# A change to a kernel

A Trainium2 kernel in Tile for eight cores. Each change is traced through the code before it is run; then its result is given, and at the end why.

## The inputs

From the reference program:

~~~python
kernel_name = 'mk_perceiver_d1_seqx_r8_e53472'
~~~

The reference program's inputs, by name, type and shape, before any split over the cores:

~~~text
x: bfloat16 [32, 64, 128]
ctx_1024: bfloat16 [32, 1601, 128]
L0_xattn_Wq: bfloat16 [128, 128]
L0_xattn_bq: bfloat16 [128]
L0_xattn_Wk: bfloat16 [128, 128]
L0_xattn_bk: bfloat16 [128]
L0_xattn_Wv: bfloat16 [128, 128]
L0_xattn_bv: bfloat16 [128]
L0_xattn_Wo: bfloat16 [128, 128]
L0_attn_w_qkv: bfloat16 [128, 384]
L0_attn_b_qkv: bfloat16 [384]
L0_attn_a_q: bfloat16 [8, 16]
L0_attn_b_q: bfloat16 [16, 8]
L0_attn_a_v: bfloat16 [8, 16]
L0_attn_b_v: bfloat16 [16, 8]
L0_attn_w_proj: bfloat16 [128, 128]
L0_attn_b_proj: bfloat16 [128]
L0_ffn_gate_w: bfloat16 [8, 128]
L0_ffn_w1: bfloat16 [8, 512, 128]
L0_ffn_w2: bfloat16 [8, 128, 512]
L0_ffn_w3: bfloat16 [8, 512, 128]
~~~

## The kernel

This version passes the check below.

~~~python
import concourse.bass as bass
from concourse import mybir
from concourse.kernels.custom_comms.mesh import tile_mesh_allgather_device
F32 = mybir.dt.float32
BF = mybir.dt.bfloat16
AF = mybir.ActivationFunctionType
ALU = mybir.AluOpType
AX = mybir.AxisListType
B, N, E, H, M = 4, 64, 128, 16, 1601
SCALE = 8 ** -0.5
SHIFT = -60.0
KAPQ, KAPK = 6.5, 8.0
SHARD = ("core_a", "core_b", "hbm")
def input_shard_spec():
    return {"x": (SHARD, None, None), "ctx_1024": (SHARD, None, None)}
def bc(ap, axis, n):
    return ap.unsqueeze(axis).broadcast_to([*ap.shape[:axis], n, *ap.shape[axis:]])
class K:
    def __init__(self, tc, ins, outs):
        self.tc, self.nc, self.ins, self.outs = tc, tc.nc, ins, outs
        self.uid = 0
    def sb(self, shape, dt, name, tag=None, bufs=None):
        kw = {}
        if bufs:
            kw["bufs"] = bufs
        return self.pool.tile(shape, dt, name=name, tag=tag or name, **kw)
    def pkv(self, shape, dt=F32):
        return self.psk.tile(shape, dt, name="pk", tag="pk")
    def pm(self, shape, dt=F32, g=0):
        if g:
            return self.pss.tile(shape, dt, name="s", tag="s")
        return self.psm.tile(shape, dt, name="pm", tag="pm")
    def load(self):
        nc, ins = self.nc, self.ins
        nc.scalar.preload_act_table_set("exp_and_others")
        self.ctxT = [self.sb([128, M], BF, f"ctxT{b}") for b in range(B)]
        self.xin = self.sb([128, 2, E], BF, "xin")
        self.wnat = self.sb([128, 4, E], BF, "wnat")
        self.rowsA = self.sb([5, E], BF, "rowsA")
        self.rowsB = self.sb([12, E], BF, "rowsB")
        self.wqkv = self.sb([128, 384], BF, "wqkv")
        self.wproj = self.sb([128, E], BF, "wproj")
        self.bproj = self.sb([1, E], BF, "bproj")
        self.w1T = self.sb([128, 4096], BF, "w1T")
        self.w3T = self.sb([128, 4096], BF, "w3T")
        self.w2T = self.sb([128, 4, 1024], BF, "w2T")
        def ctx(b, lo, hi):
            nc.sync.dma_start_transpose(out=self.ctxT[b][:, lo:hi], in_=ins["ctx_1024"][b][lo:hi, :])
        def wl(q, i, k):
            q.dma_start(out=self.wnat[:, i, :], in_=ins["L0_xattn_" + k][:, :])
        nc.scalar.dma_start(out=self.xin[:], in_=ins["x"].rearrange("(g b) n d -> (b n) g d", b=2))
        ctx(0, 0, 512)
        wl(nc.scalar, 0, "Wk")
        wl(nc.scalar, 1, "Wq")
        wl(nc.scalar, 2, "Wv")
        ctx(0, 512, 1600)
        nc.sync.dma_start(out=self.rowsA[0:4, :], in_=ins["ctx_1024"][:, 1600, :])
        for b in range(1, B):
            ctx(b, 0, 1600)
        nc.sync.dma_start_transpose(out=self.w1T[:], in_=ins["L0_ffn_w1"].rearrange("e h d -> (e h) d"))
        nc.sync.dma_start_transpose(out=self.w3T[:], in_=ins["L0_ffn_w3"].rearrange("e h d -> (e h) d"))
        nc.sync.dma_start_transpose(out=self.w2T[:], in_=ins["L0_ffn_w2"].rearrange("e d h -> (e d) h"))
        self.consts0()
    def load2(self):
        nc, ins = self.nc, self.ins
        g = nc.gpsimd
        row = lambda n, lo, hi, at: g.dma_start(out=self.rowsB[at : at + (hi - lo) // 128, :], in_=ins[n][lo:hi].rearrange("(o d) -> o d", d=128))
        g.dma_start(out=self.wnat[:, 3, :], in_=ins["L0_xattn_Wo"][:, :])
        row("L0_xattn_bv", 0, 128, 0)
        row("L0_attn_b_qkv", 0, 384, 1)
        g.dma_start(out=self.rowsB[4:12, :], in_=ins["L0_ffn_gate_w"][:, :])
        g.dma_start(out=self.wqkv[:], in_=ins["L0_attn_w_qkv"][:, :])
        g.dma_start(out=self.wproj[:], in_=ins["L0_attn_w_proj"][:, :])
        g.dma_start(out=self.bproj[:], in_=ins["L0_attn_b_proj"].rearrange("(o d) -> o d", o=1))
        self.lora = {}
        for k in ("q", "v"):
            a = self.sb([8, 16], BF, "la" + k)
            b_ = self.sb([16, 8], BF, "lb" + k)
            g.dma_start(out=a[:], in_=ins["L0_attn_a_" + k][:, :])
            g.dma_start(out=b_[:], in_=ins["L0_attn_b_" + k][:, :])
            self.lora[k] = (a, b_)
    def consts0(self):
        g = self.nc.gpsimd
        g.dma_start(out=self.rowsA[4:5, :], in_=self.ins["L0_xattn_bq"].rearrange("(o d) -> o d", o=1))
        self.half = self.sb([128, 1], F32, "half")
        g.memset(self.half[:], -0.5)
        self.ident = self.sb([128, 128], BF, "ident")
        g.memset(self.ident[:], 0.0)
        g.affine_select(out=self.ident[:], in_=self.ident[:], pattern=[[-1, 128]], base=0, channel_multiplier=1, compare_op=ALU.not_equal, fill=1.0)
        m16 = self.sb([128, 16], BF, "m16")
        g.memset(m16[:], 1.0)
        g.affine_select(out=m16[:], in_=m16[:], pattern=[[-8, 16]], base=0, channel_multiplier=1, compare_op=ALU.is_ge, fill=0.0)
        g.affine_select(out=m16[:], in_=m16[:], pattern=[[8, 16]], base=7, channel_multiplier=-1, compare_op=ALU.is_ge, fill=0.0)
        self.m16 = m16
    def consts1(self):
        v = self.nc.vector
        self.vaug = [self.sb([128, 13, 8, 17], BF, f"vaug{b}") for b in range(B)]
        self.v2aug = [self.sb([128, 8, 17], BF, f"v2aug{b}") for b in range(2)]
        for t in self.vaug:
            v.memset(t[:, :, :, 16:17], 1.0)
        for t in self.v2aug:
            v.memset(t[:, :, 16:17], 1.0)
        self.ones = self.sb([1, 128], BF, "ones")
        v.memset(self.ones[:], 1.0)
    def masks(self):
        nc = self.nc
        m16 = self.m16
        self.mask8 = self.sb([128, 8], BF, "mask8")
        nc.vector.tensor_add(self.mask8[:], m16[:, 0:8], m16[:, 8:16])
        self.par = self.sb([128, 2], F32, "par")
        nc.vector.tensor_reduce(out=self.par[:], in_=m16[:].rearrange("p (a b) -> p b a", b=2), axis=AX.X, op=ALU.add)
    def prep_w(self, i):
        nc = self.nc
        ps = self.pm([128, E], BF)
        nc.tensor.transpose(ps[:], self.wnat[:, i, :], self.ident[:])
        nc.vector.tensor_copy(self.wT[:, i, :], ps[:])
    def prep_rows(self):
        nc = self.nc
        ps = self.pm([128, 5], BF)
        nc.tensor.transpose(ps[:], self.rowsA[:], self.ident[0:5, 0:5])
        self.colsA = self.sb([128, 5], BF, "colsA")
        nc.vector.tensor_copy(self.colsA[:], ps[:])
        self.bqf0 = self.sb([128, 1], F32, "bqf0")
        nc.vector.tensor_copy(self.bqf0[:], self.colsA[:, 4:5])
    def prep2(self):
        nc = self.nc
        self.prep_w(3)
        yield
        ps = self.pm([128, 12], BF)
        nc.tensor.transpose(ps[:], self.rowsB[:], self.ident[0:12, 0:12])
        self.cols = self.sb([128, 12], BF, "cols")
        nc.vector.tensor_copy(self.cols[:], ps[:])
        self.gateT = self.cols[:, 4:12]
        self.wo2 = self.sb([128, 2, E], BF, "wo2")
        self.wp2 = self.sb([128, 2, E], BF, "wp2")
        for hh in range(2):
            nc.vector.tensor_scalar(out=self.wo2[:, hh, :], in0=self.wT[:, 3, :], scalar1=self.par[:, hh : hh + 1], scalar2=None, op0=ALU.mult)
            nc.vector.tensor_scalar(out=self.wp2[:, hh, :], in0=self.wproj[:], scalar1=self.par[:, hh : hh + 1], scalar2=None, op0=ALU.mult)
        yield
        i8 = self.ident[0:8, 0:8]
        r8 = self.sb([8, 16, 8], BF, "r8")
        nc.vector.tensor_copy(r8[:], bc(i8, 1, 16))
        self.wqv = self.sb([128, 2, E], BF, "wqv")
        self.bqv = self.sb([128, 2], BF, "bqv")
        self.bqf = self.sb([128, 2], F32, "bqf")
        for i, k in enumerate(("q", "v")):
            a, b_ = self.lora[k]
            bt = self.sb([16, 16, 8], BF, "bt" + k)
            nc.vector.tensor_copy(bt[:], bc(b_[:], 1, 16))
            yield
            ps = self.pm([16, 128])
            nc.tensor.matmul(ps[:], a[:], r8[:].rearrange("p a b -> p (a b)"), start=True, stop=True)
            aT = self.sb([16, 128], BF, "aT" + k)
            nc.vector.tensor_scalar(out=aT[:], in0=ps[:], scalar1=2.0, scalar2=None, op0=ALU.mult)
            yield
            ps2 = self.pm([128, 128])
            nc.tensor.matmul(ps2[:], aT[:], bt[:].rearrange("p a b -> p (a b)"), start=True, stop=True)
            m = self.sb([128, 16, 8], F32, "bdf" + k)
            nc.vector.tensor_tensor(out=m[:], in0=ps2[:].rearrange("p (a b) -> p a b", b=8), in1=bc(self.m16[:], 2, 8), op=ALU.mult)
            mb = self.sb([128, 128], BF, "bdm" + k)
            nc.vector.tensor_add(mb[:], m[:].rearrange("p a b -> p (a b)"), self.ident[:])
            wsl = self.wqkv[:, 0:128] if k == "q" else self.wqkv[:, 256:384]
            yield
            ps3 = self.pm([128, 128], BF)
            nc.tensor.transpose(ps3[:], wsl, self.ident[:])
            wt = self.sb([128, 128], BF, "wt" + k)
            nc.vector.tensor_copy(wt[:], ps3[:])
            yield
            ps4 = self.pm([128, 130])
            nc.tensor.matmul(ps4[:, 0:128], wt[:], mb[:], start=True, stop=True)
            nc.tensor.matmul(ps4[:, 128:129], mb[:], self.cols[:, 1 + 2 * i : 2 + 2 * i], start=True, stop=True)
            nc.vector.tensor_copy(self.wqv[:, i, :], ps4[:, 0:128])
            nc.vector.tensor_copy(self.bqv[:, i : i + 1], ps4[:, 128:129])
            nc.vector.tensor_copy(self.bqf[:, i : i + 1], ps4[:, 128:129])
            yield
        ps = self.pm([128, 2, E])
        nc.tensor.matmul(ps[:, 0, :], self.cols[:, 0:1].broadcast_to([128, 128]), self.wT[:, 3, :], start=True, stop=True)
        nc.tensor.matmul(ps[:, 1, :], self.bqv[:, 1:2].broadcast_to([128, 128]), self.wproj[:], start=True, stop=False)
        nc.tensor.matmul(ps[:, 1, :], self.ones[:], self.bproj[:], start=False, stop=True)
        self.crow = self.sb([128, 2, E], F32, "crow")
        nc.vector.tensor_copy(self.crow[:], ps[:])
        self.xc = self.sb([128, 2, E], F32, "xc")
        nc.gpsimd.tensor_tensor(self.xc[:], self.xin[:], bc(self.crow[:, 0, :], 1, 2), ALU.add)
        yield
    def layernorm(self, x, tag, g=0):
        nc = self.nc
        st = self.sb([128, 6], F32, "st" + tag, bufs=2)
        mv = self.sb([128, 2], F32, "mv" + tag, bufs=2)
        nc.vector.bn_stats(st[:], x)
        nc.vector.bn_aggr(mv[:], st[:])
        ve = self.sb([128, 1], F32, "ve" + tag, bufs=2)
        nc.vector.tensor_scalar(out=ve[:], in0=mv[:, 1:2], scalar1=1e-5, scalar2=None, op0=ALU.add)
        rs = self.sb([128, 1], F32, "rs" + tag, bufs=2)
        nc.gpsimd.tensor_tensor(rs[:], ve[:], self.half[:], ALU.pow)
        yield
        if tag != "a" and g == 0:
            yield
        xn = self.sb([128, E], BF, "xn" + tag, bufs=2)
        nc.vector.tensor_scalar(out=xn[:], in0=x, scalar1=mv[:, 0:1], scalar2=rs[:, 0:1], op0=ALU.subtract, op1=ALU.mult)
        yield
        ps = self.pm([128, 128], BF, g)
        nc.tensor.transpose(ps[:], xn[:], self.ident[:])
        t = self.sb([128, 128], BF, "tp" + tag, bufs=2)
        nc.vector.tensor_copy(t[:], ps[:])
        yield
        return t
    def clampq(self, qps, bias, tag):
        nc = self.nc
        qc = self.sb([128, 128], BF, "qc" + tag, bufs=2)
        nc.vector.tensor_scalar(out=qc[:], in0=qps, scalar1=bias, scalar2=KAPQ, op0=ALU.add, op1=ALU.min)
        nc.vector.tensor_scalar(out=qc[:], in0=qc[:], scalar1=-KAPQ, scalar2=None, op0=ALU.max)
        return qc
    def blockdiag(self, qc, bp, eng, tag, mask):
        nh = mask.shape[1]
        bd = self.sb([128, nh, 64], BF, f"bd{tag}{bp}", bufs=2)
        q = qc[:, bp * 64 : bp * 64 + 64]
        for h0 in range(0, nh, 8):
            self.last_pool = eng.tensor_tensor(out=bd[:, h0 : h0 + 8], in0=bc(q, 1, 8), in1=bc(mask[:, h0 : h0 + 8], 2, 64), op=ALU.mult)
        return bd
    def q_pair(self, g):
        nc = self.nc
        xnT = yield from self.layernorm(self.xin[:, g, :], "a")
        ps = self.pm([128, 128])
        nc.tensor.matmul(ps[:], self.wT[:, 1, :], xnT[:], start=True, stop=True)
        qc = self.clampq(ps[:], self.bqf0[:], "a")
        yield
        if g == 0:
            self.bds[0] = self.blockdiag(qc, 0, nc.vector, "a", self.mask8)
            yield
        else:
            self.bds[2] = self.blockdiag(qc, 0, nc.gpsimd, "a", self.mask8)
        self.bds[2 * g + 1] = self.blockdiag(qc, 1, nc.gpsimd, "a", self.mask8)
    def kmat(self, b, c0):
        lo, hi = c0 * 128, min(M, c0 * 128 + 512)
        ps = self.pkv([128, 512])
        self.nc.tensor.matmul(ps[:, : hi - lo], self.wT[:, 0, :], self.ctxT[b][:, lo:hi], start=True, stop=True)
        return ps
    def kevac(self, b, c0, ps):
        lo, hi = c0 * 128, min(M, c0 * 128 + 512)
        if b not in self.kt:
            self.kt[b] = self.sb([128, M], BF, f"kt{b}")
        self.nc.vector.tensor_scalar(out=self.kt[b][:, lo:hi], in0=ps[:, : hi - lo], scalar1=KAPK, scalar2=-KAPK, op0=ALU.min, op1=ALU.max)
    def kv(self, b):
        nc = self.nc
        for c0 in range(0, 13, 4):
            lo, hi = c0 * 128, min(M, c0 * 128 + 512)
            if c0 == 8:
                nc.vector.tensor_copy(self.ctxT[b][:, 1600:1601], self.colsA[:, b : b + 1])
            if b + c0 > 0:
                self.kevac(b, c0, self.kmat(b, c0))
                yield
            ps = self.pkv([128, 4, 8, 16])
            nch = min(4, 13 - c0)
            for j in range(nch):
                k0, k1 = (c0 + j) * 128, min(M, (c0 + j) * 128 + 128)
                nc.tensor.matmul(ps[: k1 - k0, j].rearrange("p a b -> p (a b)"), self.ctxT[b][:, k0:k1], self.wT[:, 2, :], start=True, stop=True)
            kp = 128 if nch == 4 else 65
            nc.vector.tensor_copy(self.vaug[b][:kp, c0 : c0 + nch, :, 0:16], ps[:kp, :nch])
            yield
    def scores(self, b, c):
        nc = self.nc
        k0, k1 = c * 128, min(M, c * 128 + 128)
        kp = k1 - k0
        bdf = self.bds[b][:].rearrange("p a n -> p (a n)")
        s = self.pss.tile([128, 1024], F32, name="s", tag="s")
        for i in range(2):
            nc.tensor.matmul(s[:kp, i * 512 : i * 512 + 512], self.kt[b][64 * i : 64 * i + 64, k0:k1], bdf[64 * i : 64 * i + 64, :], start=True, stop=True)
        return s, kp, (b, c)
    def exp(self, s, kp, _):
        p = self.sb([128, 1024], BF, "p", bufs=6)
        self.nc.scalar.activation(p[:kp, :], s[:kp, :], AF.Exp, scale=SCALE, bias=SHIFT)
        return p
    def av(self, b, c, kp, p):
        if c == 0:
            self.po[b] = self.pso.tile([128, 8, 32], F32, name="po", tag="po")
        po = self.po[b]
        v = self.vaug[b][:kp, c].rearrange("p a b -> p (a b)")
        for hp in range(8):
            n = min(32, 136 - 17 * hp)
            self.nc.tensor.matmul(po[:, hp, 0:n], p[:kp, hp * 128 : hp * 128 + 128], v[:, 17 * hp : 17 * hp + n], start=(c == 0 and hp == 0), stop=(c == 12 and hp == 7), skip_group_check=True)
    def normalise1(self, po, tag):
        nc = self.nc
        rd = self.sb([128, 8], F32, "rd" + tag, bufs=2)
        nc.vector.reciprocal(rd[:], po[:, :, 16])
        on = self.sb([128, 8, 16], BF, "on" + tag, bufs=2)
        nc.vector.tensor_tensor(out=on[:], in0=po[:, :, 0:16], in1=bc(rd[:], 2, 16), op=ALU.mult)
        return on
    def normalise2(self, on, tag, g=0):
        nc = self.nc
        ps = self.pkv([128, 128], BF) if tag == "x" else self.pm([128, 128], BF, g)
        nc.tensor.transpose(ps[:], on[:].rearrange("p a b -> p (a b)"), self.ident[:])
        t = self.sb([128, 128], BF, "ot" + tag, bufs=2)
        nc.vector.tensor_copy(t[:], ps[:])
        return t
    def project(self, ots, w2, g):
        nc = self.nc
        ps = self.pm([128, 128], F32, g)
        for bp in range(2):
            for hh in range(2):
                nc.tensor.matmul(ps[64 * bp : 64 * bp + 64, :], ots[bp][:, hh * 64 : hh * 64 + 64], w2[:, hh, :], start=(hh == 0), stop=(hh == 1))
        return ps
    def self_scores(self, kc, bd):
        s = self.pss.tile([128, 1024], F32, name="s", tag="s")
        for i in range(2):
            for bp in range(2):
                self.nc.tensor.matmul(s[64 * bp : 64 * bp + 64, i * 512 : i * 512 + 512], kc[64 * i : 64 * i + 64, bp * 64 : bp * 64 + 64], bd[bp][64 * i : 64 * i + 64].rearrange("p a n -> p (a n)"), start=True, stop=True)
        return s
    def tail(self, g):
        nc = self.nc
        ps = self.project([self.ots[2 * g], self.ots[2 * g + 1]], self.wo2, g)
        x1 = self.sb([128, E], F32, "x1", bufs=2)
        nc.vector.tensor_add(x1[:], ps[:], self.xc[:, g, :])
        xnT = yield from self.layernorm(x1[:], "b", g)
        x1c = self.sb([128, E], F32, "x1c", bufs=2)
        nc.gpsimd.tensor_tensor(x1c[:], x1[:], self.crow[:, 1, :], ALU.add)
        ps = self.pm([128, 3, 128], F32, g)
        nc.tensor.matmul(ps[:, 0, :], self.wqv[:, 0, :], xnT[:], start=True, stop=True)
        nc.tensor.matmul(ps[:, 1, :], self.wqkv[:, 128:256], xnT[:], start=True, stop=True)
        nc.tensor.matmul(ps[:, 2, :], xnT[:], self.wqv[:, 1, :], start=True, stop=True)
        kc = self.sb([128, 128], BF, "kc", bufs=2)
        nc.vector.tensor_scalar(out=kc[:], in0=ps[:, 1, :], scalar1=KAPK, scalar2=-KAPK, op0=ALU.min, op1=ALU.max)
        qc = self.clampq(ps[:, 0, :], self.bqf[:, 0:1], "b")
        bd = [self.blockdiag(qc, 1, nc.gpsimd, "b", self.mask8)]
        self.hold = self.hold or self.last_pool.ins
        bd.insert(0, self.blockdiag(qc, 0, nc.vector, "b", self.mask8))
        va = self.v2aug[g]
        nc.vector.tensor_copy(va[:, :, 0:16], ps[:, 2, :].rearrange("p (a b) -> p a b", b=16))
        yield
        if g == 0:
            yield
            yield
        if g == 0:
            self.extra = (kc, bd)
            while self.extra is not None:
                yield
            p = self.p2
            yield
        else:
            sc = self.self_scores(kc, bd)
            p = self.sb([128, 1024], BF, "p", bufs=6)
            for i in range(2):
                self.last_exp = nc.scalar.activation(p[:, i * 512 : i * 512 + 512], sc[:, i * 512 : i * 512 + 512], AF.Exp, scale=SCALE, bias=SHIFT)
        ons = []
        for bp in range(2):
            po = self.pm([128, 8, 17], F32, g)
            for hp in range(8):
                nc.tensor.matmul(po[:, hp, :], p[64 * bp : 64 * bp + 64, hp * 128 : hp * 128 + 128], va[64 * bp : 64 * bp + 64, hp, :], start=(hp == 0), stop=(hp == 7), skip_group_check=True)
            ons.append(self.normalise1(po, "b"))
            yield
        ots = []
        for bp in range(2):
            ots.append(self.normalise2(ons[bp], "b", g))
        yield
        ps = self.project(ots, self.wp2, g)
        x2 = self.sb([128, E], F32, "x2", bufs=2)
        nc.vector.tensor_add(x2[:], ps[:], x1c[:])
        xT = yield from self.layernorm(x2[:], "c", g)
        ps = self.pm([128, 8], F32, g)
        nc.tensor.matmul(ps[:], xT[:], self.gateT, start=True, stop=True)
        sc = self.sb([128, 8], F32, "sc", bufs=2)
        nc.vector.tensor_copy(sc[:], ps[:])
        top = self.sb([128, 8], F32, "top", bufs=2)
        nc.vector.max(top[:], sc[:])
        mid = self.sb([128, 1], F32, "mid", bufs=2)
        nc.vector.tensor_scalar(out=mid[:], in0=top[:, 0:1], scalar1=top[:, 1:2], scalar2=-0.5, op0=ALU.add, op1=ALU.mult)
        yield
        ex = self.sb([128, 8], F32, "ex", bufs=2)
        nc.scalar.activation(ex[:], sc[:], AF.Tanh, bias=mid[:, 0:1])
        em = self.sb([128, 8], F32, "em", bufs=2)
        nc.vector.tensor_scalar(out=em[:], in0=sc[:], scalar1=top[:, 1:2], scalar2=0.5, op0=ALU.is_ge, op1=ALU.mult)
        yield
        cw = self.sb([128, 16], F32, "cw", bufs=2)
        nc.vector.scalar_tensor_tensor(out=cw[:, 0:8], in0=ex[:], scalar=1.0, in1=em[:], op0=ALU.add, op1=ALU.mult)
        if g == 0:
            nc.vector.tensor_scalar(out=cw[:, 8:16], in0=cw[:, 0:8], scalar1=0.5, scalar2=None, op0=ALU.mult)
        self.moe_in[g] = (x2, xT, cw)
        yield
    def up(self, g, e, cs, dst):
        for w, t in zip((self.w1T, self.w3T), dst):
            for i, c in enumerate(cs):
                self.nc.tensor.matmul(t[:, i * 128 : i * 128 + 128], w[:, e * 512 + c * 128 : e * 512 + c * 128 + 128], self.moe_in[g][1][:], start=True, stop=True)
    def moe_part(self, g, e, cs, a, b, tanh):
        nc = self.nc
        n = 128 * len(cs)
        self.up(g, e, cs, (a, b))
        u = self.sb([128, n], BF, f"u{n}", bufs=4)
        h = self.sb([128, n], BF, f"h{n}", bufs=6)
        if tanh:
            th = self.sb([128, n], BF, f"th{n}", bufs=3)
            nc.scalar.activation(th[:], a, AF.Tanh, scale=0.5)
            nc.vector.scalar_tensor_tensor(out=u[:], in0=th[:], scalar=1.0, in1=a, op0=ALU.add, op1=ALU.mult)
        else:
            i = nc.scalar.activation(u[:], a, AF.Silu)
            self.tc.add_manual_dep(i.ins, self.last_exp.ins.name, mybir.DependencyInfo(mybir.DependencyClass.NoSync, mybir.DependencyReason.DATA), reason="silu's table follows exp's")
        nc.vector.tensor_tensor(out=h[:], in0=u[:], in1=b, op=ALU.mult)
        return [h[:, c * 128 : c * 128 + 128] for c in range(len(cs))]
    def moe_down(self, g, e, hs, tanh):
        nc = self.nc
        py = self.pm([128, 128])
        for c in range(4):
            nc.tensor.matmul(py[:], hs[c], self.w2T[:, c, e * 128 : e * 128 + 128], start=(c == 0), stop=(c == 3))
        x2, _, cw = self.moe_in[g]
        src = x2 if e == 0 else self.acc[g]
        dst = self.sb([128, E], F32, "acc", bufs=4) if e < 7 else None
        nc.vector.scalar_tensor_tensor(out=(dst[:] if dst else self.res[:, g, :]), in0=py[:], scalar=cw[:, 8 * tanh + e : 8 * tanh + e + 1], in1=src[:], op0=ALU.mult, op1=ALU.add)
        self.acc[g] = dst
    def moe0(self):
        for e in range(8):
            tanh = int(e < 3)
            hs = []
            for k in range(2):
                t = self.pkv([128, 2, 256])
                hs += self.moe_part(0, e, (2 * k, 2 * k + 1), t[:, 0], t[:, 1], tanh)
            self.moe_down(0, e, hs, tanh)
    def moe1(self):
        for e in range(8):
            t = self.pss.tile([128, 1024], F32, name="s", tag="s")
            self.moe_down(1, e, self.moe_part(1, e, range(4), t[:, 0:512], t[:, 512:1024], 0), 0)
    def finish_batch(self, b):
        on = self.normalise1(self.po[b], "x")
        yield
        self.ots[b] = self.normalise2(on, "x")
        self.done.add(b)
        yield
    def run(self):
        tc, nc = self.tc, self.nc
        with tc.sbuf_pool(name="sb", bufs=1) as self.pool, tc.psum_pool(name="pss", bufs=2) as self.pss, tc.psum_pool(name="pso", bufs=1) as self.pso, tc.psum_pool(name="psk", bufs=2) as self.psk, tc.psum_pool(name="psm", bufs=1) as self.psm:
            self.res = self.sb([128, 2, E], BF, "res")
            self.every = [self.sb([128, 8, E], BF, f"every{g}") for g in range(2)]
            self.wT = self.sb([128, 4, E], BF, "wT")
            self.hold = None
            self.kt, self.po, self.ots, self.bds, self.moe_in, self.acc = {}, {}, {}, {}, {}, {}
            with tc.manual_schedule():
                self.body()
            tc.hold_ready_signals([list(range(8))], self.hold)
            self.end()
            for g in range(2):
                tile_mesh_allgather_device(tc, self.every[g][:], self.res[:, g, :], "R p f -> S p R f", replica_groups=[list(range(8))])
                nc.sync.dma_start(out=self.outs[0].rearrange("(r g b) n d -> (b n) g r d", g=2, b=2)[:, g], in_=self.every[g][:])
    def body(self):
        self.load()
        self.consts1()
        self.masks()
        q0 = self.q_pair(0)
        next(q0)
        self.load2()
        self.prep_w(0)
        kvg = (x for b in range(B) for x in self.kv(b))
        kvn = 1
        kps = self.kmat(0, 0)
        next(q0)
        self.kevac(0, 0, kps)
        self.prep_w(1)
        next(q0)
        self.prep_rows()
        next(q0)
        next(q0)
        self.prep_w(2)
        self.done = set()
        self.xrun = False
        def fillers():
            for _ in q0:
                yield
            yield
            yield from self.q_pair(1)
            yield from self.prep2()
            while 1 not in self.done:
                yield
            yield from self.tail(0)
        fg = fillers()
        self.extra = None
        chunks = [(b, c) for b in range(B) for c in range(13)]
        s = self.scores(*chunks[0])
        pend = []
        urgent = None
        t = 0
        while s is not None:
            p = self.exp(*s)
            if s[2] is None:
                self.p2, self.extra, self.xrun = p, None, False
            else:
                pend.append((*s[2], s[1], p))
            if self.extra and not self.xrun:
                self.xrun = True
                s = (self.self_scores(*self.extra), 128, None)
            else:
                t += 1
                s = self.scores(*chunks[t]) if t < len(chunks) else None
            next(fg, None)
            n = 0
            while len(pend) > 1 and n < 2 and not (urgent and pend[0][1] == 0):
                a = pend.pop(0)
                self.av(*a)
                n += 1
                if a[1] == 12:
                    urgent = self.finish_batch(a[0])
                    next(urgent)
                    break
            else:
                if urgent:
                    next(urgent)
                    urgent = None
            if kvn < min(32, (t + 5) * 8 / 13):
                next(kvg)
                kvn += 1
        for a in pend:
            self.av(*a)
        self.fg = fg
    def end(self):
        for _ in self.finish_batch(3):
            pass
        for _ in self.tail(1):
            pass
        for _ in self.fg:
            pass
        self.moe0()
        self.moe1()
def kernel(tc, ins, outs):
    K(tc, ins, outs).run()
~~~

## The check

Each version is built for the chip and then run in the instruction-level simulator with its race detector on. The run must end, and the outputs must be finite and agree with the reference within bounds. A version can fail by a data race, a semaphore race, a deadlock, NaN or inf, wrong values, a read of memory that it has not written, or a refusal by the build. The simulator fills memory that was never written with NaN and refuses most reads of bytes that still belong to an earlier tile. Tile gives a tile its slot at its first write; tiles of one tag take their slots in the order in which the code first writes them, while other ready work may be reordered; a deadlock over slots is found when the kernel is built.

## Change 1, to the kernel above

~~~diff
--- before.py
+++ after.py
@@ -10,6 +10,7 @@
 SCALE = 8 ** -0.5
 SHIFT = -60.0
 KAPQ, KAPK = 6.5, 8.0
+GROUPS = ((0, 1), (2,), (3,))
 SHARD = ("core_a", "core_b", "hbm")
 def input_shard_spec():
     return {"x": (SHARD, None, None), "ctx_1024": (SHARD, None, None)}
@@ -27,7 +28,7 @@
     def pkv(self, shape, dt=F32):
         return self.psk.tile(shape, dt, name="pk", tag="pk")
     def pm(self, shape, dt=F32, g=0):
-        if g:
+        if g == 2:
             return self.pss.tile(shape, dt, name="s", tag="s")
         return self.psm.tile(shape, dt, name="pm", tag="pm")
     def load(self):
@@ -50,6 +51,7 @@
             q.dma_start(out=self.wnat[:, i, :], in_=ins["L0_xattn_" + k][:, :])
         nc.scalar.dma_start(out=self.xin[:], in_=ins["x"].rearrange("(g b) n d -> (b n) g d", b=2))
         ctx(0, 0, 512)
+        self.xr = self.sb([64, 2, E], BF, "xr")
         wl(nc.scalar, 0, "Wk")
         wl(nc.scalar, 1, "Wq")
         wl(nc.scalar, 2, "Wv")
@@ -65,6 +67,7 @@
         nc, ins = self.nc, self.ins
         g = nc.gpsimd
         row = lambda n, lo, hi, at: g.dma_start(out=self.rowsB[at : at + (hi - lo) // 128, :], in_=ins[n][lo:hi].rearrange("(o d) -> o d", d=128))
+        g.dma_start(out=self.xr[:], in_=ins["x"][2:4].rearrange("b n d -> n b d"))
         g.dma_start(out=self.wnat[:, 3, :], in_=ins["L0_xattn_Wo"][:, :])
         row("L0_xattn_bv", 0, 128, 0)
         row("L0_attn_b_qkv", 0, 384, 1)
@@ -95,7 +98,7 @@
     def consts1(self):
         v = self.nc.vector
         self.vaug = [self.sb([128, 13, 8, 17], BF, f"vaug{b}") for b in range(B)]
-        self.v2aug = [self.sb([128, 8, 17], BF, f"v2aug{b}") for b in range(2)]
+        self.v2aug = [self.sb([128, 8, 17], BF, f"v2aug{b}") for b in range(3)]
         for t in self.vaug:
             v.memset(t[:, :, :, 16:17], 1.0)
         for t in self.v2aug:
@@ -179,28 +182,35 @@
         nc.tensor.matmul(ps[:, 1, :], self.ones[:], self.bproj[:], start=False, stop=True)
         self.crow = self.sb([128, 2, E], F32, "crow")
         nc.vector.tensor_copy(self.crow[:], ps[:])
-        self.xc = self.sb([128, 2, E], F32, "xc")
-        nc.gpsimd.tensor_tensor(self.xc[:], self.xin[:], bc(self.crow[:, 0, :], 1, 2), ALU.add)
+        xc0 = self.sb([128, E], F32, "xc0")
+        nc.gpsimd.tensor_tensor(xc0[:], self.xin[:, 0, :], self.crow[:, 0, :], ALU.add)
+        xcr = self.sb([64, 2, E], F32, "xcr")
+        nc.gpsimd.tensor_tensor(xcr[:], self.xr[:], bc(self.crow[0:64, 0, :], 1, 2), ALU.add)
+        self.xc = [xc0[:], xcr[:, 0, :], xcr[:, 1, :]]
         yield
     def layernorm(self, x, tag, g=0):
         nc = self.nc
-        st = self.sb([128, 6], F32, "st" + tag, bufs=2)
-        mv = self.sb([128, 2], F32, "mv" + tag, bufs=2)
+        nt = x.shape[0]
+        tag = f"{tag}{nt}"
+        st = self.sb([nt, 6], F32, "st" + tag, bufs=2)
+        mv = self.sb([nt, 2], F32, "mv" + tag, bufs=2)
         nc.vector.bn_stats(st[:], x)
         nc.vector.bn_aggr(mv[:], st[:])
-        ve = self.sb([128, 1], F32, "ve" + tag, bufs=2)
+        ve = self.sb([nt, 1], F32, "ve" + tag, bufs=2)
         nc.vector.tensor_scalar(out=ve[:], in0=mv[:, 1:2], scalar1=1e-5, scalar2=None, op0=ALU.add)
-        rs = self.sb([128, 1], F32, "rs" + tag, bufs=2)
-        nc.gpsimd.tensor_tensor(rs[:], ve[:], self.half[:], ALU.pow)
-        yield
-        if tag != "a" and g == 0:
-            yield
-        xn = self.sb([128, E], BF, "xn" + tag, bufs=2)
+        rs = self.sb([nt, 1], F32, "rs" + tag, bufs=2)
+        if tag[0] == "b" and g == 0:
+            self.hold = self.last_pool.ins
+        nc.gpsimd.tensor_tensor(rs[:], ve[:], self.half[:nt], ALU.pow)
+        yield
+        if tag[0] != "a":
+            yield
+        xn = self.sb([nt, E], BF, "xn" + tag, bufs=2)
         nc.vector.tensor_scalar(out=xn[:], in0=x, scalar1=mv[:, 0:1], scalar2=rs[:, 0:1], op0=ALU.subtract, op1=ALU.mult)
         yield
-        ps = self.pm([128, 128], BF, g)
-        nc.tensor.transpose(ps[:], xn[:], self.ident[:])
-        t = self.sb([128, 128], BF, "tp" + tag, bufs=2)
+        ps = self.pm([128, nt], BF, g)
+        nc.tensor.transpose(ps[:], xn[:], self.ident[:nt, :nt])
+        t = self.sb([128, nt], BF, "tp" + tag, bufs=2)
         nc.vector.tensor_copy(t[:], ps[:])
         yield
         return t
@@ -293,129 +303,157 @@
         nc.vector.tensor_copy(t[:], ps[:])
         return t
     def project(self, ots, w2, g):
-        nc = self.nc
-        ps = self.pm([128, 128], F32, g)
-        for bp in range(2):
+        ps = self.pm([64 * len(ots), 128], F32, g)
+        for bp in range(len(ots)):
             for hh in range(2):
-                nc.tensor.matmul(ps[64 * bp : 64 * bp + 64, :], ots[bp][:, hh * 64 : hh * 64 + 64], w2[:, hh, :], start=(hh == 0), stop=(hh == 1))
+                self.nc.tensor.matmul(ps[64 * bp : 64 * bp + 64, :], ots[bp][:, hh * 64 : hh * 64 + 64], w2[:, hh, :], start=(hh == 0), stop=(hh == 1))
         return ps
     def self_scores(self, kc, bd):
         s = self.pss.tile([128, 1024], F32, name="s", tag="s")
         for i in range(2):
-            for bp in range(2):
-                self.nc.tensor.matmul(s[64 * bp : 64 * bp + 64, i * 512 : i * 512 + 512], kc[64 * i : 64 * i + 64, bp * 64 : bp * 64 + 64], bd[bp][64 * i : 64 * i + 64].rearrange("p a n -> p (a n)"), start=True, stop=True)
+            for bp in range(len(bd)):
+                o = s[64 * bp : 64 * bp + 64, i * 512 : i * 512 + 512] if len(bd) == 2 else s[64 * i : 64 * i + 64, 0:512]
+                self.nc.tensor.matmul(o, kc[64 * i : 64 * i + 64, bp * 64 : bp * 64 + 64], bd[bp][64 * i : 64 * i + 64].rearrange("p a n -> p (a n)"), start=True, stop=True)
         return s
+    def self_exp(self, s, nb):
+        p = self.sb([128, 1024], BF, "p", bufs=6)
+        n = 512 * nb
+        self.last_exp = self.nc.scalar.activation(p[:, :n], s[:, :n], AF.Exp, scale=SCALE, bias=SHIFT)
+        return p
     def tail(self, g):
         nc = self.nc
-        ps = self.project([self.ots[2 * g], self.ots[2 * g + 1]], self.wo2, g)
-        x1 = self.sb([128, E], F32, "x1", bufs=2)
-        nc.vector.tensor_add(x1[:], ps[:], self.xc[:, g, :])
+        bs = GROUPS[g]
+        nb = len(bs)
+        nt = 64 * nb
+        def sb(shape, dt, name):
+            return self.sb(shape, dt, f"{name}_{nt}", bufs=2)
+        ps = self.project([self.ots[b] for b in bs], self.wo2, g)
+        x1 = sb([nt, E], F32, "x1")
+        nc.vector.tensor_add(x1[:], ps[:], self.xc[g])
         xnT = yield from self.layernorm(x1[:], "b", g)
-        x1c = self.sb([128, E], F32, "x1c", bufs=2)
-        nc.gpsimd.tensor_tensor(x1c[:], x1[:], self.crow[:, 1, :], ALU.add)
+        x1c = sb([nt, E], F32, "x1c")
+        nc.gpsimd.tensor_tensor(x1c[:], x1[:], self.crow[:nt, 1, :], ALU.add)
         ps = self.pm([128, 3, 128], F32, g)
-        nc.tensor.matmul(ps[:, 0, :], self.wqv[:, 0, :], xnT[:], start=True, stop=True)
-        nc.tensor.matmul(ps[:, 1, :], self.wqkv[:, 128:256], xnT[:], start=True, stop=True)
-        nc.tensor.matmul(ps[:, 2, :], xnT[:], self.wqv[:, 1, :], start=True, stop=True)
-        kc = self.sb([128, 128], BF, "kc", bufs=2)
-        nc.vector.tensor_scalar(out=kc[:], in0=ps[:, 1, :], scalar1=KAPK, scalar2=-KAPK, op0=ALU.min, op1=ALU.max)
-        qc = self.clampq(ps[:, 0, :], self.bqf[:, 0:1], "b")
-        bd = [self.blockdiag(qc, 1, nc.gpsimd, "b", self.mask8)]
-        self.hold = self.hold or self.last_pool.ins
-        bd.insert(0, self.blockdiag(qc, 0, nc.vector, "b", self.mask8))
+        nc.tensor.matmul(ps[:, 0, :nt], self.wqv[:, 0, :], xnT[:], start=True, stop=True)
+        nc.tensor.matmul(ps[:, 1, :nt], self.wqkv[:, 128:256], xnT[:], start=True, stop=True)
+        for i in range(2 // nb):
+            nc.tensor.matmul(ps[64 * i : 64 * i + nt, 2, :], xnT[:], self.wqv[:, 1, :], start=True, stop=True)
+        qc = sb([128, nt], BF, "qcb")
+        nc.vector.tensor_scalar(out=qc[:], in0=ps[:, 0, :nt], scalar1=self.bqf[:, 0:1], scalar2=KAPQ, op0=ALU.add, op1=ALU.min)
+        kc = sb([128, nt], BF, "kc")
+        nc.vector.tensor_scalar(out=kc[:], in0=ps[:, 1, :nt], scalar1=KAPK, scalar2=-KAPK, op0=ALU.min, op1=ALU.max)
+        bd = []
+        for bp in range(nb):
+            t = sb([128, 8, 64], BF, f"bdb{bp}")
+            nc.vector.scalar_tensor_tensor(out=t[:], in0=bc(qc[:, bp * 64 : bp * 64 + 64], 1, 8), scalar=-KAPQ, in1=bc(self.mask8[:], 2, 64), op0=ALU.max, op1=ALU.mult)
+            bd.append(t)
         va = self.v2aug[g]
         nc.vector.tensor_copy(va[:, :, 0:16], ps[:, 2, :].rearrange("p (a b) -> p a b", b=16))
         yield
-        if g == 0:
-            yield
-            yield
-        if g == 0:
+        if self.in_main:
+            yield
             self.extra = (kc, bd)
             while self.extra is not None:
                 yield
             p = self.p2
             yield
         else:
-            sc = self.self_scores(kc, bd)
-            p = self.sb([128, 1024], BF, "p", bufs=6)
-            for i in range(2):
-                self.last_exp = nc.scalar.activation(p[:, i * 512 : i * 512 + 512], sc[:, i * 512 : i * 512 + 512], AF.Exp, scale=SCALE, bias=SHIFT)
+            p = self.self_exp(self.self_scores(kc, bd), nb)
         ons = []
-        for bp in range(2):
+        for bp in range(nb):
             po = self.pm([128, 8, 17], F32, g)
             for hp in range(8):
-                nc.tensor.matmul(po[:, hp, :], p[64 * bp : 64 * bp + 64, hp * 128 : hp * 128 + 128], va[64 * bp : 64 * bp + 64, hp, :], start=(hp == 0), stop=(hp == 7), skip_group_check=True)
+                if nb == 2:
+                    r, c = 64 * bp, hp * 128
+                else:
+                    r, c = 64 * (hp // 4), hp % 4 * 128
+                nc.tensor.matmul(po[:, hp, :], p[r : r + 64, c : c + 128], va[r : r + 64, hp, :], start=(hp == 0), stop=(hp == 7), skip_group_check=True)
             ons.append(self.normalise1(po, "b"))
             yield
         ots = []
-        for bp in range(2):
+        for bp in range(nb):
             ots.append(self.normalise2(ons[bp], "b", g))
         yield
         ps = self.project(ots, self.wp2, g)
-        x2 = self.sb([128, E], F32, "x2", bufs=2)
+        x2 = sb([nt, E], F32, "x2")
         nc.vector.tensor_add(x2[:], ps[:], x1c[:])
         xT = yield from self.layernorm(x2[:], "c", g)
-        ps = self.pm([128, 8], F32, g)
+        ps = self.pm([nt, 8], F32, g)
         nc.tensor.matmul(ps[:], xT[:], self.gateT, start=True, stop=True)
-        sc = self.sb([128, 8], F32, "sc", bufs=2)
+        sc = sb([nt, 8], F32, "sc")
         nc.vector.tensor_copy(sc[:], ps[:])
-        top = self.sb([128, 8], F32, "top", bufs=2)
+        top = sb([nt, 8], F32, "top")
         nc.vector.max(top[:], sc[:])
-        mid = self.sb([128, 1], F32, "mid", bufs=2)
+        mid = sb([nt, 1], F32, "mid")
         nc.vector.tensor_scalar(out=mid[:], in0=top[:, 0:1], scalar1=top[:, 1:2], scalar2=-0.5, op0=ALU.add, op1=ALU.mult)
         yield
-        ex = self.sb([128, 8], F32, "ex", bufs=2)
+        ex = sb([nt, 8], F32, "ex")
         nc.scalar.activation(ex[:], sc[:], AF.Tanh, bias=mid[:, 0:1])
-        em = self.sb([128, 8], F32, "em", bufs=2)
+        em = sb([nt, 8], F32, "em")
         nc.vector.tensor_scalar(out=em[:], in0=sc[:], scalar1=top[:, 1:2], scalar2=0.5, op0=ALU.is_ge, op1=ALU.mult)
         yield
-        cw = self.sb([128, 16], F32, "cw", bufs=2)
+        cw = sb([nt, 16], F32, "cw")
         nc.vector.scalar_tensor_tensor(out=cw[:, 0:8], in0=ex[:], scalar=1.0, in1=em[:], op0=ALU.add, op1=ALU.mult)
-        if g == 0:
+        if g < 2:
             nc.vector.tensor_scalar(out=cw[:, 8:16], in0=cw[:, 0:8], scalar1=0.5, scalar2=None, op0=ALU.mult)
         self.moe_in[g] = (x2, xT, cw)
         yield
-    def up(self, g, e, cs, dst):
-        for w, t in zip((self.w1T, self.w3T), dst):
-            for i, c in enumerate(cs):
-                self.nc.tensor.matmul(t[:, i * 128 : i * 128 + 128], w[:, e * 512 + c * 128 : e * 512 + c * 128 + 128], self.moe_in[g][1][:], start=True, stop=True)
-    def moe_part(self, g, e, cs, a, b, tanh):
-        nc = self.nc
-        n = 128 * len(cs)
-        self.up(g, e, cs, (a, b))
-        u = self.sb([128, n], BF, f"u{n}", bufs=4)
-        h = self.sb([128, n], BF, f"h{n}", bufs=6)
-        if tanh:
-            th = self.sb([128, n], BF, f"th{n}", bufs=3)
-            nc.scalar.activation(th[:], a, AF.Tanh, scale=0.5)
-            nc.vector.scalar_tensor_tensor(out=u[:], in0=th[:], scalar=1.0, in1=a, op0=ALU.add, op1=ALU.mult)
-        else:
-            i = nc.scalar.activation(u[:], a, AF.Silu)
-            self.tc.add_manual_dep(i.ins, self.last_exp.ins.name, mybir.DependencyInfo(mybir.DependencyClass.NoSync, mybir.DependencyReason.DATA), reason="silu's table follows exp's")
-        nc.vector.tensor_tensor(out=h[:], in0=u[:], in1=b, op=ALU.mult)
-        return [h[:, c * 128 : c * 128 + 128] for c in range(len(cs))]
     def moe_down(self, g, e, hs, tanh):
         nc = self.nc
-        py = self.pm([128, 128])
+        nt = 64 * len(GROUPS[g])
+        py = self.pso.tile([nt, 128], F32, name="po", tag="po") if g == 2 else self.pm([nt, 128])
         for c in range(4):
             nc.tensor.matmul(py[:], hs[c], self.w2T[:, c, e * 128 : e * 128 + 128], start=(c == 0), stop=(c == 3))
         x2, _, cw = self.moe_in[g]
-        src = x2 if e == 0 else self.acc[g]
-        dst = self.sb([128, E], F32, "acc", bufs=4) if e < 7 else None
-        nc.vector.scalar_tensor_tensor(out=(dst[:] if dst else self.res[:, g, :]), in0=py[:], scalar=cw[:, 8 * tanh + e : 8 * tanh + e + 1], in1=src[:], op0=ALU.mult, op1=ALU.add)
+        src = self.acc.get(g, x2)
+        dst = self.sb([nt, E], F32, f"acc{nt}", bufs=4) if e < 7 else self.res[g]
+        nc.vector.scalar_tensor_tensor(out=dst[:], in0=py[:], scalar=cw[:, 8 * tanh + e : 8 * tanh + e + 1], in1=src[:], op0=ALU.mult, op1=ALU.add)
         self.acc[g] = dst
-    def moe0(self):
-        for e in range(8):
-            tanh = int(e < 3)
-            hs = []
-            for k in range(2):
-                t = self.pkv([128, 2, 256])
-                hs += self.moe_part(0, e, (2 * k, 2 * k + 1), t[:, 0], t[:, 1], tanh)
-            self.moe_down(0, e, hs, tanh)
-    def moe1(self):
-        for e in range(8):
-            t = self.pss.tile([128, 1024], F32, name="s", tag="s")
-            self.moe_down(1, e, self.moe_part(1, e, range(4), t[:, 0:512], t[:, 512:1024], 0), 0)
+    def moe(self, g):
+        nc = self.nc
+        nt = 64 * len(GROUPS[g])
+        n = 512 if g == 2 else 256
+        cols = [(e, c) for e in range(8) for c in range(4)]
+        per = n // nt
+        hs = [[] for _ in range(8)]
+        tanh = [0] * 8
+        ready, cur = [], None
+        for at in range(0, 32 + per, per):
+            down, ready = ready, []
+            if cur:
+                a, b = cur[1][:, 0, :], cur[1][:, 1, :]
+                t = tanh[cur[0][0][0]]
+                u = self.sb([128, n], BF, f"u{n}", bufs=4)
+                h = self.sb([128, n], BF, f"h{n}", bufs=6)
+                if t:
+                    th = self.sb([128, n], BF, f"th{n}", bufs=3)
+                    nc.scalar.activation(th[:], a, AF.Tanh, scale=0.5)
+                    nc.vector.scalar_tensor_tensor(out=u[:], in0=th[:], scalar=1.0, in1=a, op0=ALU.add, op1=ALU.mult)
+                else:
+                    i = nc.scalar.activation(u[:], a, AF.Silu)
+                    self.tc.add_manual_dep(i.ins, self.last_exp.ins.name, mybir.DependencyInfo(mybir.DependencyClass.NoSync, mybir.DependencyReason.DATA), reason="silu's table follows exp's")
+                nc.vector.tensor_tensor(out=h[:], in0=u[:], in1=b, op=ALU.mult)
+                for j, (e, c) in enumerate(cur[0]):
+                    hs[e].append(h[:, j * nt : j * nt + nt])
+                    if c == 3:
+                        ready.append(e)
+            for e in down:
+                self.moe_down(g, e, hs[e], tanh[e])
+            cur = None
+            if at < 32:
+                part = cols[at : at + per]
+                if part[0][1] == 0 and g < 2 and (self.in_main or self.tanhs > 0):
+                    tanh[part[0][0]] = 1
+                    self.tanhs -= not self.in_main
+                tl = (self.pss.tile([128, 2, 512], F32, name="s", tag="s") if g == 2 else self.pkv([128, 2, 256]))
+                for w, k in ((self.w1T, 0), (self.w3T, 1)):
+                    for j, (e, c) in enumerate(part):
+                        nc.tensor.matmul(tl[:, k, j * nt : j * nt + nt], w[:, e * 512 + c * 128 : e * 512 + c * 128 + 128], self.moe_in[g][1][:], start=True, stop=True)
+                cur = (part, tl)
+            yield
+        for e in ready:
+            self.moe_down(g, e, hs[e], tanh[e])
+        yield
     def finish_batch(self, b):
         on = self.normalise1(self.po[b], "x")
         yield
@@ -425,18 +463,20 @@
     def run(self):
         tc, nc = self.tc, self.nc
         with tc.sbuf_pool(name="sb", bufs=1) as self.pool, tc.psum_pool(name="pss", bufs=2) as self.pss, tc.psum_pool(name="pso", bufs=1) as self.pso, tc.psum_pool(name="psk", bufs=2) as self.psk, tc.psum_pool(name="psm", bufs=1) as self.psm:
-            self.res = self.sb([128, 2, E], BF, "res")
-            self.every = [self.sb([128, 8, E], BF, f"every{g}") for g in range(2)]
+            nts = [64 * len(bs) for bs in GROUPS]
+            self.res = [self.sb([n, E], BF, f"res{g}") for g, n in enumerate(nts)]
+            every = [self.sb([n, 8, E], BF, f"every{g}") for g, n in enumerate(nts)]
+            self.in_main, self.tanhs = True, 2
             self.wT = self.sb([128, 4, E], BF, "wT")
-            self.hold = None
             self.kt, self.po, self.ots, self.bds, self.moe_in, self.acc = {}, {}, {}, {}, {}, {}
             with tc.manual_schedule():
                 self.body()
             tc.hold_ready_signals([list(range(8))], self.hold)
             self.end()
-            for g in range(2):
-                tile_mesh_allgather_device(tc, self.every[g][:], self.res[:, g, :], "R p f -> S p R f", replica_groups=[list(range(8))])
-                nc.sync.dma_start(out=self.outs[0].rearrange("(r g b) n d -> (b n) g r d", g=2, b=2)[:, g], in_=self.every[g][:])
+            out = self.outs[0].rearrange("(r b) n d -> r b n d", b=B)
+            for g, bs in enumerate(GROUPS):
+                tile_mesh_allgather_device(tc, every[g][:], self.res[g][:], "R p f -> S p R f", replica_groups=[list(range(8))])
+                nc.sync.dma_start(out=out[:, bs[0] : bs[-1] + 1].rearrange("r b n d -> (b n) r d"), in_=every[g][:])
     def body(self):
         self.load()
         self.consts1()
@@ -467,7 +507,15 @@
             while 1 not in self.done:
                 yield
             yield from self.tail(0)
-        fg = fillers()
+            yield from self.moe(0)
+        def fillers1():
+            while 2 not in self.done:
+                yield
+            while self.extra:
+                yield
+            yield from self.tail(1)
+            yield from self.moe(1)
+        fg, fg1 = fillers(), fillers1()
         self.extra = None
         chunks = [(b, c) for b in range(B) for c in range(13)]
         s = self.scores(*chunks[0])
@@ -475,18 +523,22 @@
         urgent = None
         t = 0
         while s is not None:
-            p = self.exp(*s)
             if s[2] is None:
-                self.p2, self.extra, self.xrun = p, None, False
+                self.p2 = self.self_exp(s[0], s[1])
+            else:
+                p = self.exp(*s)
+            if s[2] is None:
+                self.extra, self.xrun = None, False
             else:
                 pend.append((*s[2], s[1], p))
             if self.extra and not self.xrun:
                 self.xrun = True
-                s = (self.self_scores(*self.extra), 128, None)
+                s = (self.self_scores(*self.extra), len(self.extra[1]), None)
             else:
                 t += 1
                 s = self.scores(*chunks[t]) if t < len(chunks) else None
             next(fg, None)
+            next(fg1, None)
             n = 0
             while len(pend) > 1 and n < 2 and not (urgent and pend[0][1] == 0):
                 a = pend.pop(0)
@@ -505,15 +557,16 @@
                 kvn += 1
         for a in pend:
             self.av(*a)
-        self.fg = fg
+        if self.extra:
+            self.p2 = self.self_exp(self.self_scores(*self.extra), len(self.extra[1]))
+            self.extra = None
+        self.in_main = False
+        self.fgs = (fg, fg1)
     def end(self):
         for _ in self.finish_batch(3):
             pass
-        for _ in self.tail(1):
-            pass
-        for _ in self.fg:
-            pass
-        self.moe0()
-        self.moe1()
+        for f in (self.tail(2), *self.fgs, self.moe(2)):
+            for _ in f:
+                pass
 def kernel(tc, ins, outs):
     K(tc, ins, outs).run()
~~~

### Trace

1. The hunks, in order.
 - `GROUPS` splits the four batches into (0,1), (2,), (3,). `pm` now sends only g == 2 to tag "s"; g 0 and 1 share tag "pm", one slot.
 - `xr` [64,2,128] is loaded on the gpsimd queue. `v2aug` has three tiles. `xc` becomes three views.
 - `layernorm` takes nt of 128 or 64, suffixes its tags with nt, and sets `hold`.
 - `project`, `self_scores`, `self_exp` and `tail` take one or two batches. With one batch, scores are folded as [2×64 partitions, 512], and the value product takes rows 0 or 64 of `p`.
 - `moe_down` and `moe` become a pipelined generator; `tl` lives across a yield in tag "pk" or "s". g == 2 uses tag "po" for `py`.
 - `run`: three results, three gathers, three output DMAs.
 - `body` and `end`: a second filler `fg1`, `in_main`, and a late flush of `extra`.

2. The generators, run by hand. Can `while self.extra is not None: yield` spin for ever in `end`?
 - `q0` has taken five nexts before the loop. In `fg`, k=0 is the bare yield, k=1–4 are `q_pair(1)`, and k=5–17 are the thirteen yields of `prep2`.
 - Chunk (0,12) is popped at k=13. Chunk (1,12) is popped at k=26, so `done` gets 1 at k=27.
 - `tail(0)` starts at k=28: layernorm yields at 28–31, QKV at 32, the `in_main` yield at 33, and `extra` is set at 34. Self scores are issued at 35, and `self_exp` clears `extra` at 36.
 - One iteration was inserted, so (2,12), chunk 38, is exponentiated at k=39 and popped at 40. `done` gets 2 at 41.
 - `tail(1)` starts at k=42, sets `extra` at 48, has its scores at 49 and is cleared at 50. It takes the value product at 51, `ots` at 52, and enters layernorm "c" at 53, the last trip.
 - So no generator is suspended between the `in_main` test and the clearing of `extra` when the loop ends. The spin is not reached.

3. PSUM slots. Does interleaving `fg` and `fg1` over the single "pm" slot deadlock? Each `pm` tile is written and read between two yields: layernorm's copy follows its transpose, QKV is consumed before the yield, `normalise1` follows the value matmuls, and `moe_down` reads `py` at once. None is held across a yield.
 Tag "pk" has two slots. `moe(0)` starts at k=47 and holds one `tl`. `kv` consumes its own tile within its step, and `normalise2(on, "x")` in `end` uses the other slot. `moe(1)` starts only after `moe(0)` is exhausted, because `end` drains `fg` before `fg1`. No three tiles are held. Banks: s 2×2, po 1, pk 2, pm 1, which is 8.

4. SBUF tags. `tail(2)` runs while `tail(1)` waits in layernorm "c64". Each 64-row tag then has at most two live tiles for `bufs=2`. The `acc64` chain of g=1 ends before g=2 begins. `h256` has six slots: an expert of g=0 takes two tiles and its down follows one trip later, so about four are live. Growth includes `xr`, a third `v2aug`, a third `every` of 2048 bytes, and the 64-row tags beside the 128-row ones.

5. New operands and their writers. `xr` is written by `g.dma_start(out=self.xr[:], ...)` before `prep2` reads it. `self.xc[1]` is [64,128] on partitions 0–63, as `project` writes for one batch. The transpose uses `ident[:64,:64]`, giving [128,64]. `for i in range(2 // nb)` writes V to rows 0–63 and 64–127, so the full read of `ps[:, 2, :]` is covered. `self.hold` is set at k=28 to the last gpsimd blockdiag of `q_pair(1)`.

6. MoE arithmetic. For g=0, per = 2 and n = 256; the trips at=0,2,...,32 evacuate one trip late, and the last `ready` is drained after the loop. For g=2, per = 8 spans two experts, with `tanh` 0 for both. For g=1, per = 4 is one expert. The doubled silu of the tanh route is matched by `cw[:, 8:16]` for g < 2. `last_exp` is set at k=36, before any Silu. The values agree.

7. Folded scores for one batch. `o = ... else s[64 * i : 64 * i + 64, 0:512]`, with stationary `kc[64 * i : 64 * i + 64, 0:64]`.
 - i=0: row tile 0, output partitions 0–63, bank 0 of the tile.
 - i=1: row tile 64, output partitions 64–127, the same bank.
 Before the change, i chose the column half `i * 512`, hence the bank, so the two row tiles never met in a bank. Now they do, though in different quadrants. The Trainium skill's PSUM page cites the vendor that different row tiles may not access one bank at the same time; its measured error is for one bank × quadrant. This pair is suspect but not certain.

8. The value product for one batch. The lines are `r, c = 64 * (hp // 4), hp % 4 * 128` and `nc.tensor.matmul(po[:, hp, :], p[r : r + 64, c : c + 128], va[r : r + 64, hp, :], ...)`.
 - hp=0..3: K=64 from partition 0, row tile 0, output all 128 partitions, columns 0–67 of `po`.
 - hp=4..7: K=64 from partition 64, row tile 64, output all 128 partitions, columns 68–135 of the same `po`.
 `po` is 8·17·4 = 544 bytes, so it lies in one bank. hp=3 and hp=4 therefore write all four quadrants of one bank from different row tiles.
 Does anything wait between them? Both are TensorE instructions on one tile, with no other engine's access in between; `normalise1` comes after hp=7. Queue order is all there is. The tensor-engine page of the Trainium skill says MATMULs on different row groups run concurrently, starts about 4 ns apart. Completing in program order does not keep their writes apart.
 The PSUM page reports such writes as a PSUM_COLLISION at four or more fp32 columns per matmul; here there are 17.

9. Was this present before? The old loop had r fixed at 64·bp for a whole `po`, and the second `po` of the tail took its slot only after `normalise1` had read the first. Row tiles 0 and 64 never wrote one bank without an evacuation between. With nb == 2 this still holds. The nb == 1 branch is new, and it is met first in `tail(1)` at k=51.

10. The gathers of 64 partitions rest on `tile_mesh_allgather_device`, whose lines are not printed. The output pattern `r b n d -> (b n) r d` matches `every[g]` in shape and batch order.

11. Ranking. The schedule, slots, coverage and arithmetic close. What remains is two row tiles writing one PSUM bank with nothing between them: in `self_scores` at k=49 on disjoint quadrants, and in the value product at k=51 on the same quadrants. The second follows directly from adjacent instructions on every schedule. The forecast is a PSUM bank conflict between TensorE writes. The remaining doubt is whether the detector treats TensorE queue order as sufficient.

Verdict before the run: it fails with a data race (chance of passing: 24 in 100).

### Result

The version failed with a data race.

~~~text
concourse.bass_interp.WorkerRaceCondition: Worker process crashed during simulation: 1 (exit code 1), 2 (exit code 1), 3 (exit code 1), 4 (exit code 1), 5 (exit code 1), 6 (exit code 1), 7 (exit code 1), 8 (exit code 1)
Worker 1 raised bass_rust.PsumBankConflict: PSUM bank conflict (core 0): PE WRITE(pm_1340) and the earlier PE WRITE(pm_1340) both use PSUM bank 7, partitions 0-31, and nothing orders them: the earlier instruction is PE instruction #1306 and engine PE is only synchronized with PE instructions through #1278. PSUM collision: two Tensor Engine matmuls from different row tiles (stationary operands at SBUF partitions 0 and 64, tiling mode 64x128) write the same PSUM bank quadrant (partitions 0-127 and 0-127) without ordering. The PE array runs different row tiles of one tiling mode concurrently; on  [cut]
Prior Instruction I-1344 :  PE Matmult out=[dt.float32@pm_1340_set+51:[[136, 128], [1, 17]]] in=[dt.bfloat16@v2aug1_164_set+51:[[136, 64], [1, 17]], dt.bfloat16@p_1301_set+384:[[1024, 64], [1, 128]]] start_tensor_calc=False stop_tensor_calc=False tile_size=(64, 128) tile_position=(0, 0) ldweights=False  layer=timed_kernel
Current Instruction I-1345 :  PE Matmult out=[dt.float32@pm_1340_set+68:[[136, 128], [1, 17]]] in=[dt.bfloat16@v2aug1_164_set+8772:[[136, 64], [1, 17]], dt.bfloat16@p_1301_set+65536:[[1024, 64], [1, 128]]] start_tensor_calc=False stop_tensor_calc=False tile_size=(64, 128) tile_position=(64, 0) ldweights=False  layer=timed_kernel
Prior Instruction Traceback:
File "kernel.py", line 572, in kernel
K(tc, ins, outs).run()
File "kernel.py", line 473, in run
self.body()
File "kernel.py", line 541, in body
next(fg1, None)
File "kernel.py", line 516, in fillers1
yield from se
~~~

## Trying a fix

Step 8 found this fault. The message's pm_1340 is the one-batch `po`: I-1344, offset 51, is hp=3 from partition 0; I-1345, offset 68, is hp=4 from partition 64. Both write bank 7, ordered only through #1278. Each row tile needs its own `po`, as the PSUM page of the Trainium skill advises.

~~~diff
--- before.py
+++ after.py
@@ -289,10 +289,11 @@
             n = min(32, 136 - 17 * hp)
             self.nc.tensor.matmul(po[:, hp, 0:n], p[:kp, hp * 128 : hp * 128 + 128], v[:, 17 * hp : 17 * hp + n], start=(c == 0 and hp == 0), stop=(c == 12 and hp == 7), skip_group_check=True)
-    def normalise1(self, po, tag):
+    def normalise1(self, po, tag, on=None, h0=0, n=8):
         nc = self.nc
         rd = self.sb([128, 8], F32, "rd" + tag, bufs=2)
-        nc.vector.reciprocal(rd[:], po[:, :, 16])
-        on = self.sb([128, 8, 16], BF, "on" + tag, bufs=2)
-        nc.vector.tensor_tensor(out=on[:], in0=po[:, :, 0:16], in1=bc(rd[:], 2, 16), op=ALU.mult)
+        nc.vector.reciprocal(rd[:, 0:n], po[:, :, 16])
+        if on is None:
+            on = self.sb([128, 8, 16], BF, "on" + tag, bufs=2)
+        nc.vector.tensor_tensor(out=on[:, h0 : h0 + n, :], in0=po[:, :, 0:16], in1=bc(rd[:, 0:n], 2, 16), op=ALU.mult)
         return on
     def normalise2(self, on, tag, g=0):
@@ -362,12 +363,13 @@
         ons = []
         for bp in range(nb):
-            po = self.pm([128, 8, 17], F32, g)
-            for hp in range(8):
-                if nb == 2:
-                    r, c = 64 * bp, hp * 128
-                else:
-                    r, c = 64 * (hp // 4), hp % 4 * 128
-                nc.tensor.matmul(po[:, hp, :], p[r : r + 64, c : c + 128], va[r : r + 64, hp, :], start=(hp == 0), stop=(hp == 7), skip_group_check=True)
-            ons.append(self.normalise1(po, "b"))
+            on = None
+            n = 4 * nb
+            for h0 in range(0, 8, n):
+                po = self.pm([128, n, 17], F32, g)
+                r = 64 * bp if nb == 2 else 16 * h0
+                for j in range(n):
+                    nc.tensor.matmul(po[:, j, :], p[r : r + 64, j * 128 : j * 128 + 128], va[r : r + 64, h0 + j, :], start=(j == 0), stop=(j == n - 1), skip_group_check=True)
+                on = self.normalise1(po, "b", on, h0, n)
+            ons.append(on)
             yield
         ots = []
~~~

For g == 1 the single "pm" slot makes the second `po` wait until `normalise1` has read the first; for g == 2 the two live in separate "s" slots. The yields, tags and banks stay as they were, and both halves fill `on` before its transpose. The folded scores keep disjoint quadrants, and those of `tail(1)` are issued before the reported pair. The risk left is a fault in the later MoE or in the 64-partition gathers. Chance of passing: 77 in 100.

The patched version passed the check.

The run confirms that one row tile per `po` closes the reported pair; the patched version was not run on a chip. It is a cure. For g == 1 the second half now waits for `normalise1` of the first; for g == 2 the halves lie in separate slots and need not wait. Each one-batch value product gains a reciprocal and a multiply. "as the PSUM page of the Trainium skill advises" is false: that page asks software to synchronise row tiles. The folded `self_scores` still puts both row tiles in one bank, on disjoint quadrants.

## Why change 1 failed

The deciding rule stands in the message: different row tiles of one tiling mode run concurrently, so queue order does not keep their writes to one bank quadrant apart. In the `nb == 2` loop each `po` uses a single row tile, and the second `po` takes the one "pm" slot only after `normalise1` has read the first.

A chip would be harmed: the PSUM page measured error 1004 at four or more fp32 columns per matmul, and here there are 17.

The trace in hindsight. Step 8 decided it, and the recount of the schedule (`extra` set at k=34 and 48, value product at k=51, last trip k=53) agrees with the loops. One sentence of step 9 is false for the old g = 1: there `pm` took both `po` tiles from tag "s", which has two slots, so the second `po` did not need the slot of the first and did not wait for its `normalise1`. The two then lay in different banks, so the conclusion of step 9, that row tiles 0 and 64 never met in a bank without an evacuation, still holds.

The result settles step 11's doubt: the detector does not take TensorE queue order as enough between row tiles of one tiling mode that write the same bank quadrant. Step 7's pair in `self_scores`, one bank but disjoint quadrants, was issued earlier, was not reported, and stays in the patched version, which passed. Its safety on a chip is not run: the vendor's sentence on the PSUM page speaks of the whole bank, the measured error only of bank and quadrant. Step 10 rested on the unprinted gather.

To carry over. When a change folds work onto both partition halves of a K=64 matmul, list, for each PSUM tile, the start partitions of the stationary operands. If two row tiles of one tiling mode write the same bank quadrant with only PE queue order between them, the writes can collide.
